# A change to a kernel

A Trainium2 kernel in raw Bass for eight cores. Each change is traced through the code before it is run; then its result is given, and at the end why.

## The inputs

From the reference program:

~~~python
kernel_name = 'mk_audio_tower_d4_tok_audfeat2048_r4_dd8985'
~~~

The reference program's inputs, by name, type and shape, before any split over the cores:

~~~text
x: float32 [64, 750, 1]
L0_tok_W: float32 [512, 128]
L0_tok_b: float32 [512]
L0_attn_wq: float32 [2048, 512]
L0_attn_wk: float32 [512, 512]
L0_attn_wv: float32 [512, 512]
L0_attn_wo: float32 [512, 2048]
L0_attn_wq_s: float32 [2048, 512]
L0_attn_wk_s: float32 [512, 512]
L0_attn_wv_s: float32 [512, 512]
L0_attn_wo_s: float32 [512, 2048]
L0_ffn_attn_norm_w: float32 [512]
L0_ffn_q_w: float32 [2048, 512]
L0_ffn_k_w: float32 [512, 512]
L0_ffn_v_w: float32 [512, 512]
L0_ffn_o_w: float32 [512, 2048]
L0_ffn_q_norm_w: float32 [128]
L0_ffn_k_norm_w: float32 [128]
L0_ffn_ffn_norm_w: float32 [512]
L0_ffn_gate_w: float32 [8, 512]
L0_ffn_wg: float32 [8, 352, 512]
L0_ffn_wu: float32 [8, 352, 512]
L0_ffn_wd: float32 [8, 512, 352]
L1_attn_W_dq: float32 [512, 256]
L1_attn_W_uq: float32 [256, 448]
L1_attn_W_qr: float32 [256, 64]
L1_attn_W_dkv: float32 [512, 341]
L1_attn_W_ukv: float32 [341, 960]
L1_attn_W_kr: float32 [512, 64]
L1_attn_W_o: float32 [512, 512]
L1_attn_q_ln_w: float32 [256]
L1_attn_q_ln_b: float32 [256]
L1_attn_kv_ln_w: float32 [341]
L1_attn_kv_ln_b: float32 [341]
L1_ffn_w_fc: float32 [2048, 512]
L1_ffn_w_proj: float32 [512, 2048]
L2_attn_Wq: float32 [512, 512]
L2_attn_Wk: float32 [128, 512]
L2_attn_Wv: float32 [128, 512]
L2_attn_Wo: float32 [512, 512]
L2_ffn_w_gate_up: float32 [4096, 512]
L2_ffn_w_proj: float32 [512, 2048]
L3_attn_gamma: float32 [512]
L3_attn_w_qkv: float32 [512, 1536]
L3_attn_w_out: float32 [1024, 512]
L3_ffn_gate_w: float32 [1408, 512]
L3_ffn_up_w: float32 [1408, 512]
L3_ffn_down_w: float32 [512, 1408]
L3_ffn_gate_s: float32 [1408]
L3_ffn_up_s: float32 [1408]
L3_ffn_down_s: float32 [512]
~~~

## The kernel

This version passes the check below. Parts that the changes do not touch are left out, as marked.

~~~python
# ... lines 1 to 3 stand in the diff
from concourse import mybir
F32, BF16, F16 = mybir.dt.float32, mybir.dt.bfloat16, mybir.dt.float16
I32, U16, I16, U8 = mybir.dt.int32, mybir.dt.uint16, mybir.dt.int16, mybir.dt.uint8
F8 = mybir.dt.float8e4
ALU, ACT, AX = mybir.AluOpType, mybir.ActivationFunctionType, mybir.AxisListType.X
P = 128
CORES = 8
SEQS, SEQ, D = 64, 10, 512
SPT = SEQS // CORES
T = SPT * SEQ
KC = D // P
SLAB = 2048
RING = 5
GROUP = 64
JOBW = 2048
# ... lines 19 to 27 stand in the diff
HALF = JOBW // 2
BYTE_UNIT = 2.0 ** -9
EXPERTS, EXPERT_I = 8, 352
# ... lines 31 to 33 left out
ATTN = {
    "L0a": dict(d=64, dp=64, heads=32, kv=8, theta=500000.0, causal=True),
    "L0f": dict(d=128, dp=128, heads=16, kv=4, theta=1000000.0, causal=True),
    "L1": dict(d=32, dp=32, heads=16, kv=16, theta=10000.0, causal=True),
    "L2": dict(d=16, dp=32, heads=32, kv=8, theta=10000.0, causal=False),
    "L3": dict(d=64, dp=64, heads=16, kv=4, theta=10000.0, causal=True),
# ... lines 40 to 49 left out
    return list(range(n)), [kv(h) for h in range(n)]
# ... lines 51 to 53 left out
    def __init__(self, sem):
        self.sem, self.total = sem, 0
    def mark(self, n=1):
        self.total += n
        return self.sem, self.total
class Buffer:
    def __init__(self, ap):
        self.ap, self.free, self.pending = ap, None, None
class Ring:
    def __init__(self, buffers):
        self.buffers, self.at = buffers, 0
    def next(self):
        b = self.buffers[self.at % len(self.buffers)]
        self.at += 1
        return b
def bc(ap, axis, n):
    a = ap.unsqueeze(axis)
    shape = list(a.shape)
    shape[axis] = n
    return a.broadcast_to(shape)
def build(nc, ins, out):
    with ExitStack() as ctx:
        def sb(name, shape, dt=F32):
# ... lines 77 to 122 left out
        ident = consts["ident"]
# ... lines 124 to 137 stand in the diff
        consts_in = signal("consts_in")
        slab_in = [signal(f"slab_in{i}") for i in range(RING)]
        nat_in = [signal(f"nat_in{i}") for i in range(3)]
        stored = {n: [signal(f"stored_{n}_{i}") for i in range(4)] for n in stores}
# ... lines 142 to 148 left out
        rowed = signal("rowed")
# ... lines 150 to 165 left out
        summed = signal("summed")
# ... lines 167 to 185 left out
        q_turned = signal("q_turned")
        q_copied = signal("q_copied")
# ... lines 188 to 190 left out
        t_meant = signal("t_meant")
# ... lines 192 to 198 stand in the diff
        full_bufs = Ring([Buffer(r) for r in full])
# ... lines 200 to 205 left out
        g_bufs, u_bufs, hidT_bufs = (Ring([Buffer(b) for b in bufs]) for bufs in (hid_g, hid_u, hidT))
        slab_list, other_loads = [], []
        class Slab:
            def __init__(self, src, after=None):
# ... lines 210 to 215 left out
                slab_list.append(self)
# ... lines 217 to 223 stand in the diff
            def pool(self, e): pass
            def late_act(self, e): pass
            def late_dve(self, e): pass
# ... lines 227 to 245 stand in the diff
                self.loaded = signal("vectors_in" + (names or ("_l3",))[0])
# ... lines 247 to 279 left out
        class Norm:
            def __init__(self, src, width, dst, written, kind="ln", vectors=None, eps2=None, in_place=False, at=0,
# ... lines 282 to 287 left out
                self.normed = normed.mark()
# ... lines 289 to 295 stand in the diff
                emit(turn)
                self.ready = turn.copied
        class NormRows(Step):
            def __init__(self, n):
                self.n = n
# ... lines 301 to 351 left out
                e.wait_ge(*n.normed)
# ... lines 353 to 359 stand in the diff
                n = self.n
                e.wait_ge(*n.normed)
                if self.bank_free:
                    e.wait_ge(*self.bank_free)
# ... lines 364 to 374 left out
        class Rows(Step):
# ... lines 376 to 391 left out
            def pe(self, e):
# ... lines 393 to 396 left out
                if self.bank_free:
                    e.wait_ge(*self.bank_free)
                for src, depth, w, c, n in self.parts:
                    kw = widths(depth)
                    for k, kn in enumerate(kw):
                        i = e.matmul(self.bank[0:T, c:c + n], src[0:kn, k, :], w[0:kn, k, :],
                                     start=(k == 0), stop=(k == len(kw) - 1))
                i.then_inc(rowed.sem, 1)
            def late_act(self, e):
                if self.row_free:
                    e.wait_ge(*self.row_free)
                e.wait_ge(*self.done)
                e.copy(self.row.ap[:, 0:self.width], self.bank[0:T, 0:self.width]).then_inc(rows_copied.sem, 1)
# ... lines 410 to 478 left out
# ... lines 479 to 485 stand in the diff
                    heads.rows.row.free = self.turned
# ... lines 487 to 497 left out
            def late_act(self, e):
                h = self.h
                e.wait_ge(*self.turned)
                e.copy(h.dst[:, 0:h.nk, :], turn_bank.ap[:, 0:h.nk * T].rearrange("p (k t) -> p k t", k=h.nk)
                       ).then_inc(heads_copied.sem, 1)
        class Values(Step):
# ... lines 504 to 511 left out
            def pool(self, e):
                if self.pad:
                    e.wait_ge(*self.done)
                    v = vbuf[:, 0:self.n // self.d * self.dp].rearrange("p (n j) -> p n j", j=self.dp)
                    e.memset(v[:, :, self.d:self.dp], 0.0).then_inc(padded.sem, 1)
            def pe(self, e):
                e.wait_ge(*self.ready)
                e.wait_ge(*self.slab.arrived)
                if self.bank_free:
                    e.wait_ge(*self.bank_free)
                kw, w = widths(self.depth), self.slab.by_depth(self.n)
                for k, kn in enumerate(kw):
                    i = e.matmul(self.bank[0:T, 0:self.n], self.src[0:kn, k, :], w[0:kn, k, :],
                                 start=(k == 0), stop=(k == len(kw) - 1))
                i.then_inc(rowed.sem, 1)
            def late_act(self, e):
                e.wait_ge(*self.done)
                o = vbuf[:, 0:self.n // self.d * self.dp].rearrange("p (n j) -> p n j", j=self.dp)[:, :, 0:self.d]
                e.copy(o, self.bank[0:T, 0:self.n].rearrange("p (n j) -> p n j", j=self.d)
# ... lines 531 to 540 stand in the diff
                c = compact_bufs.next()
                self.c_buf, self.c, self.c_free = c, c.ap, c.free
                self.centred, self.exped = centred.mark(), exped.mark()
            def pe(self, e):
                e.wait_ge(*self.qr)
# ... lines 546 to 564 left out
                    e.tensor_tensor(masked[n][:, :, :], s["bank"][0:T, 0:4 * T].rearrange("p (h k) -> p h k", h=4),
                                    bc(consts["block"][:, :], 1, 4), ALU.mult).then_inc(scores_read.sem, 1)
# ... lines 567 to 585 left out
            def __init__(self, sc):
                self.sc = sc
            def act(self, e):
                self.sc.exp(e)
# ... lines 590 to 613 left out
        class Turn(Step):
            def __init__(self, sc):
                self.sc, self.quads = sc, []
# ... lines 617 to 623 stand in the diff
                sc.full_buf.free = self.quads[-1]["turned"]
            def pe(self, e):
                e.wait_ge(*self.sc.expanded)
# ... lines 627 to 632 left out
            def late_act(self, e):
                if self.g_free:
                    e.wait_ge(*self.g_free)
                for n, s in enumerate(self.quads):
                    e.wait_ge(*s["turned"])
                    e.copy(self.g[:, 4 * n:4 * n + 4, :], s["bank"][0:T, 0:4 * T].rearrange("p (h k) -> p h k", h=4)
                           ).then_inc(probs_copied.sem, 1)
# ... lines 640 to 646 stand in the diff
# ... lines 647 to 659 left out
            def late_act(self, e):
                e.wait_ge(*self.mixed)
                p0, p1 = self.part
                e.copy(oT[p0:p1, self.o0:self.o0 + 4, :], mix_bank.ap[p0:p1, 0:4 * T].rearrange("p (c t) -> p c t", c=4)
                       ).then_inc(mix_copied.sem, 1)
# ... lines 665 to 676 left out
        def attend(items, kr, vr):
            sc, sm, tu, n = {}, {}, {}, len(items)
            for i in range(n + 3):
# ... lines 680 to 683 left out
                if 1 <= i < n + 1:
# ... lines 685 to 691 stand in the diff
                    emit(tu[i - 2])
                if i >= 3:
# ... lines 694 to 700 stand in the diff
                    steps.append(Late(m))
            return m.copied
        class Project(Step):
            def __init__(self, slab, at, last, ready, dst):
                self.slab, self.at, self.last, self.ready, self.dst = slab, at, last, ready, dst
                self.bank, self.bank_free = acc_bank.ap, acc_bank.free if at == 0 else None
                self.done = slab.read = (added if last else downed).mark()
                if last:
                    self.summed = acc_bank.free = summed.mark()
            def pe(self, e):
                e.wait_ge(*self.ready)
                e.wait_ge(*self.slab.arrived)
                if self.bank_free:
                    e.wait_ge(*self.bank_free)
                for c in range(4):
                    i = e.matmul(self.bank[0:T, :], oT[:, self.at + c, :], self.slab.by_depth(D)[:, c, :],
                                 start=(self.at + c == 0), stop=(self.last and c == 3))
                i.then_inc(self.done[0], 1)
            def late_dve(self, e):
                if self.last:
                    e.wait_ge(*self.done)
                    e.tensor_tensor(self.dst[:, :], self.bank[0:T, :], self.dst[:, :], ALU.add).then_inc(summed.sem, 1)
                    e.wait_ge(*self.summed)
# ... lines 724 to 728 left out
        def rows_of(jobs):
            made, heads, results = [], {}, {}
            for t in range(len(jobs) + 2):
                if t < len(jobs):
                    made.append(emit(jobs[t][0]()))
                    if jobs[t][1] is None:
                        results[t] = (made[t].copied, made[t].pad)
# ... lines 736 to 742 stand in the diff
# ... lines 743 to 799 left out
            def late_act(self, e):
                e.wait_ge(*self.centred)
                e.activation(probs8[:, 0, :], probs8[:, 0, :], ACT.Exp).then_inc(exped.sem, 1)
        class Up(Step):
            def __init__(self, kind, c, n, mats, ready):
# ... lines 805 to 818 left out
                for (slab, _), u in zip(mats, self.upped):
                    slab.read = u
            def pe(self, e):
                e.wait_ge(*self.ready)
                for bank, free, done, (slab, w) in zip(self.banks, self.frees, self.upped, self.mats):
                    e.wait_ge(*slab.arrived)
                    if free:
                        e.wait_ge(*free)
                    xs = x_parts if self.kind == "silu_rms" else [xT]
                    for k in range(KC):
                        rhs = w(k)
                        o = bank[0:T, 0:self.n]
                        if len(rhs.shape) == 3:
# ... lines 832 to 849 left out
            def late_dve(self, e):
# ... lines 851 to 878 left out
                if self.kind == "silu_rms":
                    e.wait_ge(*self.done)
                    e.bn_stats(stats[:, c, :], self.o).then_inc(in_order.sem, 1)
                    e.wait_ge(*in_order.mark())
# ... lines 883 to 890 stand in the diff
# ... lines 891 to 916 left out
        class Down(Step):
# ... lines 918 to 930 left out
            def pe(self, e):
                e.wait_ge(*self.turn.copied)
                e.wait_ge(*self.slab.arrived)
                if self.bank_free:
                    e.wait_ge(*self.bank_free)
                w, ws = self.slab.by_depth(D), widths(self.up.n)
                if self.turn.parts:
                    e.wait_ge(*self.turn.split)
                xs = self.turn.parts or [self.turn.to.ap]
                for j, n in enumerate(ws):
                    for x in xs:
                        i = e.matmul(acc_bank.ap[0:T, :], x[0:n, j, :], w[0:n, j, :],
                                     start=(self.first and j == 0 and x is xs[0]),
                                     stop=(self.last and j == len(ws) - 1 and x is xs[-1]))
                i.then_inc(added.sem if self.last else downed.sem, 1)
            def late_dve(self, e):
# ... lines 947 to 968 left out
                i.then_inc(summed.sem, 1)
                e.wait_ge(*self.summed)
        def mlp(kind, nchunks, n, ups, down, ready, vectors=None):
            up, turn = {}, {}
            for c in range(nchunks + 2):
# ... lines 974 to 992 stand in the diff
            slab = Slab(w[:, c * KC * n:(c + 1) * KC * n], after)
# ... lines 994 to 997 left out
        class Job:
            def __init__(self, matrix, j):
# ... lines 1000 to 1010 left out
                if self.up:
                    self.load = w[4 * j * P:4 * (j + 1) * P, :].rearrange("(c p) i -> p c i", p=P)
                    self.store = stores[matrix][:, j * JOBW:(j + 1) * JOBW]
# ... lines 1014 to 1021 stand in the diff
                    e.wait_ge(*self.load_free)
                e.dma_start(self.w.rearrange("p (c i) -> p c i", i=D) if self.up else self.w, self.load
                            ).then_inc(self.in_sem, 16)
            def store_view(self, ap):
                return ap if self.up else ap.rearrange("p (c n) -> p c n", n=P)
        jobs = []
# ... lines 1028 to 1031 left out
        by_step = [[w_err[4][:, :].bitcast(BF16)[:, (2 * k + i) * P:(2 * k + i + 1) * P] for i in range(2)] for k in range(16)]
# ... lines 1033 to 1039 stand in the diff
            b = ring.next()
            assert b.pending is None or b.pending.planned
            free, b.pending = b.free, reader
            return b, free
        class Amax(Step):
            def __init__(self, job):
                self.job = job
                job.stat = stat_bufs.next()
                self.done = job.based = q_based.mark()
# ... lines 1049 to 1060 left out
            def __init__(self, job):
                self.job = job
                b = v_bufs.next()
                job.v_buf, job.v, self.free = b, b.ap, b.free
                job.abs_done = q_abs.mark()
            def act(self, e):
                e.wait_ge(*self.job.arrived)
                if self.free:
                    e.wait_ge(*self.free)
                e.activation(self.job.v, self.job.w, ACT.Abs).then_inc(q_abs.sem, 1)
        class Scaled(Step):
            def __init__(self, job):
                self.job = job
                job.scaled = q_scaled.mark()
            def dve(self, e):
                e.wait_ge(*self.job.abs_done)
                v = by_group(self.job.v)
                e.tensor_tensor(v, v, bc(self.job.stat[:, 2, :], 2, GROUP), ALU.mult).then_inc(q_scaled.sem, 1)
        class Steps(Step):
            def __init__(self):
                self.made = [q_stepped.mark(2) for _ in by_step]
            def pool(self, e):
                e.wait_ge(*start.first)
                for k, (plus, minus) in enumerate(by_step):
                    n = (FIRST_STEP + k) / BYTE_UNIT
                    e.tensor_scalar(plus, ident[:, :], n, None, ALU.mult).then_inc(q_stepped.sem, 1)
                    e.tensor_scalar(minus, ident[:, :], -n, None, ALU.mult).then_inc(q_stepped.sem, 1)
        class Candidate:
# ... lines 1089 to 1095 stand in the diff
                b = r_bufs.next()
                c.r_buf, c.r, self.free = b, b.ap, b.free
                c.placed = q_placed.mark()
            def act(self, e):
                c = self.c
                e.wait_ge(*c.job.scaled)
                if self.free:
                    e.wait_ge(*self.free)
                e.activation(c.r, c.job.v, ACT.Relu, bias=QMAX, scale=-1.0 / c.n).then_inc(q_placed.sem, 1)
        class Differ(Step):
# ... lines 1106 to 1112 stand in the diff
                    c.r_buf.free = c.job.v_buf.free = c.differed[1]
# ... lines 1114 to 1137 left out
        class Squared(Step):
            def __init__(self, c):
                self.c = c
# ... lines 1141 to 1150 stand in the diff
                    e.wait_ge(*self.free)
                for half in range(2):
                    e.wait_ge(*c.differed[half])
# ... lines 1154 to 1172 left out
            def __init__(self, job):
                self.job = job
                job.chosen = q_chosen.mark()
                job.errs_buf.free = job.chosen
# ... lines 1177 to 1194 left out
        class Dequant(Step):
            def __init__(self, job):
                self.job = job
                b = q_bufs.next()
                self.q, self.free = b.ap, b.free
                job.done = b.free = q_done.mark()
            def dve(self, e):
# ... lines 1202 to 1207 left out
                e.tensor_scalar(q, q, QMAX, -QMAX, ALU.min, ALU.max).then_inc(in_order.sem, 1)
# ... lines 1209 to 1234 stand in the diff
                    e.wait_ge(*self.bank_free)
# ... lines 1236 to 1247 left out
            def __init__(self, aps, holders):
                self.holders, self.free = holders, None
                self.w, self.mag, self.sign, self.more = [
                    ap[:, :] if ap.dtype == BF16 else ap[:, :].bitcast(BF16)[:, i * JOBW:(i + 1) * JOBW]
                    for ap in aps for i in range(1 if ap.dtype == BF16 else 2)]
# ... lines 1253 to 1259 left out
            def __init__(self, job):
                job.set = sets.next()
                self.job = job
                self.free = [job.set.free] if job.set.free else [b.free for b in job.set.holders if b.free]
                job.narrow = job.buf.free = t_narrow.mark()
# ... lines 1265 to 1273 left out
            def __init__(self, job):
                self.job = job
                job.split = t_split.mark()
            def dve(self, e):
                s = self.job.set
                e.wait_ge(*self.job.narrow)
                e.tensor_scalar(s.sign.bitcast(U16), s.w.bitcast(U16), 0x8000, None, ALU.bitwise_and).then_inc(t_split.sem, 1)
        class FoldMagnitude(Step):
            planned = False
            def __init__(self, job):
                self.job = job
                self.bank, self.bank_free = take_bank(mean_banks, self)
# ... lines 1286 to 1295 stand in the diff
                    e.wait_ge(*self.bank_free)
# ... lines 1297 to 1316 left out
            def __init__(self, job, part):
                self.job, self.part = job, part
                if part == 2:
                    job.done = q_done.mark()
# ... lines 1321 to 1335 left out
            def pe(self, e):
                e.wait_ge(*self.first)
            act = pe
            def dve(self, e):
                self.pe(e)
                e.tensor_copy(ident16[:, :], ident[:, :]).then_inc(ident_set.sem, 1)
        class Constants(Step):
            def pe(self, e):
                e.wait_ge(*self.consts)
                e.wait_ge(*self.ident)
# ... lines 1346 to 1401 stand in the diff
            period = 3
            for s in range(period * len(todo) + 7):
                for turn in late:
                    turn.late()
                late = []
                for j in range(len(todo)):
                    at = s - period * j
                    if at == 0:
                        narrow = Narrow(jobs[INT5_JOBS + j])
                        steps.append(narrow)
                        if j + 2 < len(todo):
                            narrow.next_job = Job(*todo[j + 2])
                    elif at == 1:
                        steps.append(Magnitude(jobs[INT5_JOBS + j]))
                    elif at == 2:
                        late.append(FoldMagnitude(jobs[INT5_JOBS + j]))
                    elif 4 <= at < 7:
                        steps.append(Third(jobs[INT5_JOBS + j], at - 4))
                    elif 7 <= at < 9:
# ... lines 1421 to 1449 stand in the diff
            def late_dve(self, e):
# ... lines 1451 to 1460 stand in the diff
        written = attention("L0a", 4, 8, n, h)
        n = Norm(h[:, :], D, xT, written, "ln_rms", vec, 1e-6)
        written = attention("L0f", 4, 4, n, side, nk=4, qw=(vec.at[1], vec.arrived), kw=(vec.at[2], vec.arrived))
# ... lines 1464 to 1466 left out
        written = mlp("moe", EXPERTS, EXPERT_I, lambda c: [plain_slab(ins[w], c, EXPERT_I) for w in ("moe_g", "moe_u")],
                      lambda c: Slab(ins["moe_d"][:, c * 3 * D:(c + 1) * 3 * D]), n)
# ... lines 1469 to 1482 left out
        kr, vr, qr = rows_of([(l1_keys, lambda r: Heads("L1", r, kT, 2, rotated)),
                              value_rows("L1", "L1_uv", ckvT, 341, D, n_kv.ready),
# ... lines 1485 to 1492 stand in the diff
        n = Norm(h[:, :], D, xT, written)
        written = attention("L2", 2, 16, n, h, c=256, ck=128)
        n = Norm(h[:, :], D, xT, written, by_group=True)
        class SplitX(Step):
            def late_dve(self, e):
                e.wait_ge(*self.normed)
# ... lines 1499 to 1512 stand in the diff
# ... lines 1513 to 1518 left out
        written = attention("L3", 2, 8, n, h, ck=256, nk=4)
# ... lines 1520 to 1526 left out
# ... lines 1527 to 1532 stand in the diff
# ... lines 1533 to 1536 left out
        def _(sp):
# ... lines 1538 to 1557 left out
            for n in stores:
                for s in stored[n]:
                    if s.total:
# ... lines 1561 to 1579 stand in the diff
    own = np.arange(T)
# ... lines 1581 to 1608 left out
    order, _ = head_order("L0a")
# ... lines 1610 to 1629 left out
    order, _ = head_order("L2")
# ... lines 1631 to 1646 left out
def kernel(**inputs):
# ... lines 1648 to 1651 left out
    ins = {n: nc.dram_tensor("in_" + n, a.shape, mybir.dt.from_np(a.dtype), kind="ExternalInput").ap()
# ... lines 1653 to 1657 left out
~~~

## The check

Each version is built for the chip and then run in the instruction-level simulator with its race detector on. The run must end, and the outputs must be finite and agree with the reference within bounds. A version can fail by a data race, a semaphore race, a deadlock, NaN or inf, wrong values, a read of memory that it has not written, or a refusal by the build. The simulator fills memory that was never written with NaN and refuses most reads of bytes that still belong to an earlier tile.

## Change 1, to the kernel above

~~~diff
--- before.py
+++ after.py
@@ -1,3 +1,4 @@
+import itertools
 from contextlib import ExitStack
 import numpy as np
 import concourse.bass as bass
@@ -19,9 +20,7 @@
 JG = JOBW // GROUP
 INT5_JOBS = 8
 QMAX = 15.0
-PACE, HOP, MLP_FILL = 1.3, 1.4, 2.8
-TERNARY_PACE = 1.7
-FIRST_UNITS = 6
+ORDER = {"pe": [], "act": [], "dve": []}
 SHRINKS = np.linspace(0.4, 1.0, 16)
 FIRST_STEP, STEPS_PER_UNIT = 10, 25.0
 DIFFER_AT, SQUARE_AT, SUM_AT = 1, 2, 3
@@ -124,14 +123,14 @@
         banks = [Buffer(ctx.enter_context(nc.psum_tensor(f"bank{i}", [P, 512], F32))) for i in range(4)]
         halves = [ctx.enter_context(nc.psum_tensor(f"half{i}", [P, HALF], F32)) for i in range(2)]
         banks += [Buffer(half[:, i * 512:(i + 1) * 512]) for half in halves for i in range(2)]
-        searching = [True]
         row_banks = Ring(banks[0:2])
         turn_bank = banks[2]
-        score_rings = {True: Ring(banks[0:2]), False: Ring(banks[3:5])}
+        score_rings = {name: Ring(banks[3:5] if name in ("L2", "L3") else banks[0:2]) for name in ATTN}
         mix_bank = banks[2]
         acc_bank = banks[3]
-        up_banks, more_up_banks = Ring(banks[0:2]), Ring([banks[i] for i in (0, 1, 5, 6)])
-        hid_rings = {True: Ring([banks[2]]), False: Ring([banks[2], banks[4]])}
+        up_banks, more_up_banks = Ring(banks[0:2]), Ring([banks[i] for i in (0, 1, 4, 5)])
+        hid_rings = {"moe": Ring([banks[2]]), "relu2": Ring([banks[2], banks[4]]), "silu_rms": Ring([banks[2]]),
+                     "scaled": Ring([banks[2], banks[6]])}
         stores = {n: nc.dram_tensor(n + "_store", [P, c * D], dt, kind="Internal").ap()[:, :]
                   for n, c, dt in (("L1_fc", 16, F32), ("L1_pr", 16, F32), ("L2_gu", 32, BF16), ("L2_dn", 16, BF16))}
         first_in = signal("first_in")
@@ -192,7 +191,7 @@
         x_split = signal("x_split")
         hid_split = signal("hid_split")
         out_stored = signal("out_stored")
-        steps = []
+        steps, quant = [], []
         row_bufs = Ring([Buffer(r) for r in rows])
         out_bufs = Ring([Buffer(r) for r in row_out])
         tmp_bufs = Ring([Buffer(r) for r in row_tmp])
@@ -217,7 +216,6 @@
             def by_depth(self, n):
                 return self.ap.rearrange("p (k n) -> p k n", n=n)
         class Step:
-            planned = False
             def pe(self, e): pass
             def act(self, e): pass
             def dve(self, e): pass
@@ -227,19 +225,12 @@
         class Late(Step):
             def __init__(self, step):
                 self.step = step
-                step.planned = True
             def act(self, e):
                 self.step.late_act(e)
             def dve(self, e):
                 self.step.late_dve(e)
-        def take_turn(step, bank):
-            if bank.pending and not bank.pending.planned:
-                bank.pending.late()
-            bank.pending = step
-        def emit(step, us=None):
-            steps.append(step)
-            fill(HOP if us is None else us)
-            steps.append(Late(step))
+        def emit(step):
+            steps.extend([step, Late(step)])
             return step
         class Vectors:
             def __init__(self, *names, pairs=None, after=()):
@@ -289,7 +280,6 @@
                 if vectors:
                     vec_buf.free = self.normed
                 steps.append(NormRows(self))
-                fill(HOP)
                 turn = NormTurn(self)
                 if not in_place:
                     norm_buf.free = turn.turned
@@ -353,7 +343,6 @@
         class NormTurn(Step):
             def __init__(self, n):
                 self.n = n
-                take_turn(self, turn_bank)
                 self.bank_free, self.turned, self.copied = turn_bank.free, normed_turned.mark(), x_copied.mark()
                 turn_bank.free = self.copied
             def pe(self, e):
@@ -479,7 +468,6 @@
         class HeadsTurn(Step):
             def __init__(self, heads):
                 self.h = heads
-                take_turn(self, turn_bank)
                 self.bank_free, self.turned, self.copied = turn_bank.free, heads_turned.mark(), heads_copied.mark()
                 turn_bank.free = self.copied
                 if heads.in_place:
@@ -531,10 +519,10 @@
                        ).then_inc(v_copied.sem, 1)
         class Scores(Step):
             def __init__(self, name, heads, q, qr, kr):
-                self.a, self.heads, self.q, self.qr, self.kr = ATTN[name], heads, q, qr, kr
+                self.name, self.a, self.heads, self.q, self.qr, self.kr = name, ATTN[name], heads, q, qr, kr
                 self.quads = []
                 for _ in range(0, len(heads), 4):
-                    b = score_rings[searching[0]].next()
+                    b = score_rings[name].next()
                     s = dict(bank=b.ap, bank_free=b.free, scored=scored.mark(), read=scores_read.mark())
                     b.free = s["read"]
                     self.quads.append(s)
@@ -617,7 +605,7 @@
                 g = fullT_bufs.next()
                 self.g_buf, self.g, self.g_free = g, g.ap, g.free
                 for _ in sc.quads:
-                    b = score_rings[searching[0]].next()
+                    b = score_rings[sc.sc.name].next()
                     s = dict(bank=b.ap, bank_free=b.free, turned=probs_turned.mark(), copied=probs_copied.mark())
                     b.free = s["copied"]
                     self.quads.append(s)
@@ -640,7 +628,6 @@
         class Mix(Step):
             def __init__(self, name, turn, heads, o0, part, vready):
                 self.a, self.turn, self.heads, self.o0, self.part, self.vready = ATTN[name], turn, heads, o0, part, vready
-                take_turn(self, mix_bank)
                 self.bank_free, self.mixed, self.copied = mix_bank.free, mixed.mark(), mix_copied.mark()
                 mix_bank.free = self.copied
                 turn.g_buf.free = self.mixed
@@ -685,7 +672,6 @@
                     sm[i - 1] = Softmax(sc[i - 1])
                     steps.append(sm[i - 1])
                 if i < n:
-                    fill(HOP)
                     steps.append(Late(sc[i]))
                 if 2 <= i < n + 2:
                     tu[i - 2] = Turn(sm[i - 2])
@@ -694,7 +680,6 @@
                     name, hs, ms, o, part, q, qr = items[i - 3]
                     m = Mix(name, tu[i - 3], ms, o, part, vr)
                     steps.append(m)
-                fill(HOP)
                 if i < n:
                     steps.append(Exp(sc[i]))
                 if i >= 3:
@@ -736,7 +721,6 @@
                 if 1 <= t <= len(jobs) and jobs[t - 1][1]:
                     heads[t - 1] = jobs[t - 1][1](made[t - 1])
                     steps.append(heads[t - 1])
-                    fill(HOP / 2)
                 if t - 2 in heads:
                     results[t - 2] = emit(HeadsTurn(heads[t - 2])).copied
             return [results[t] for t in range(len(jobs))]
@@ -883,8 +867,7 @@
         class HidTurn(Step):
             def __init__(self, up):
                 self.up = up
-                b, self.to = hid_rings[searching[0]].next(), hidT_bufs.next()
-                take_turn(self, b)
+                b, self.to = hid_rings[up.kind].next(), hidT_bufs.next()
                 self.bank, self.bank_free, self.turned, self.copied = b.ap, b.free, hid_turned.mark(), hid_copied.mark()
                 self.to_free = self.to.free
                 b.free = self.copied
@@ -974,19 +957,16 @@
                 if c < nchunks:
                     up[c] = Up(kind, c, n, ups(c), ready.ready)
                     steps.append(up[c])
-                    fill(MLP_FILL)
                 if 1 <= c <= nchunks:
                     turn[c - 1] = HidTurn(up[c - 1])
                     steps.append(turn[c - 1])
                 if c < nchunks:
                     steps.append(Late(up[c]))
                 if 1 <= c <= nchunks:
-                    fill(HOP)
                     steps.append(Late(turn[c - 1]))
                 if c >= 2:
                     dn = Down(turn[c - 2], down(c - 2), c == nchunks + 1, vectors if c == nchunks + 1 else None)
                     steps.append(dn)
-                    fill(MLP_FILL / 2)
             steps.append(Late(dn))
             return dn.summed
         def plain_slab(w, c, n, after=None):
@@ -1014,8 +994,8 @@
                 else:
                     self.load = w[j * P:(j + 1) * P, :]
                     self.store = stores[matrix].rearrange("p (c n) -> p c n", n=D)[:, :, j * P:(j + 1) * P]
-                self.slab_at = len(slab_list)
-                if n < INT5_JOBS + 2:
+                self.slab_at = (0, 2, 5)[n] if n < 3 else None
+                if n < 3:
                     other_loads.append(self)
             def start_load(self, e):
                 if self.load_free:
@@ -1033,7 +1013,8 @@
         v_bufs = Ring([Buffer(w[:, :]) for w in w_ratio])
         err_bufs = Ring([Buffer(w[:, :, :]) for w in errs])
         stat_bufs = Ring([w for w in gstat])
-        mean_banks, late_turn_banks = Ring(banks[5:7]), Ring(banks[7:8])
+        mean_banks, turned_banks = Ring(banks[6:7]), Ring(banks[7:8])
+        half_free = [None, None]
         def by_group(ap):
             return ap.rearrange("p (g i) -> p g i", i=GROUP)
         def take_bank(ring, reader):
@@ -1089,7 +1070,6 @@
             def __init__(self, job, k, before):
                 self.job, self.k, self.n = job, k, FIRST_STEP + k
                 self.before = before
-                self.last = k == 15 and job.number == INT5_JOBS - 1
         class Place(Step):
             def __init__(self, c):
                 self.c = c
@@ -1106,7 +1086,7 @@
             def __init__(self, c):
                 self.c = c
                 c.differed = [q_differed.mark(), q_differed.mark()]
-                self.read = c.before.squared if c.before else [None, None]
+                self.read = list(half_free)
                 if c.k:
                     c.before.r_buf.free = c.differed[1]
                 if c.k == 15:
@@ -1141,10 +1121,7 @@
                 b = d_bufs.next()
                 c.d_buf, c.d, self.free = b, b.ap, b.free
                 c.squared = [q_sq.mark(), q_sq.mark()]
-                if c.last:
-                    searching[0] = False
-                    for i in range(4):
-                        banks[4 + i].free = c.squared[i // 2]
+                half_free[:] = c.squared
             def act(self, e):
                 c = self.c
                 if self.free:
@@ -1209,26 +1186,49 @@
                 e.wait_ge(*in_order.mark())
                 e.tensor_tensor(by_group(job.w), by_group(q), bc(job.stat[:, 0, :], 2, GROUP), ALU.mult
                                 ).then_inc(q_done.sem, 1)
+        class TurnHalf(Step):
+            def __init__(self, job, half):
+                self.job, self.half, self.read = job, half, half_free[half]
+                self.turned, self.copied = q_turned.mark(), q_copied.mark()
+                half_free[half] = self.copied
+                if half:
+                    self.stored = stored[job.matrix][job.number % 4].mark(16)
+                    job.buf.free = self.stored
+            def pe(self, e):
+                e.wait_ge(*self.job.done)
+                e.wait_ge(*self.read)
+                for i in range(0, HALF, P):
+                    c = self.half * HALF + i
+                    t = e.transpose(halves[self.half][:, i:i + P], self.job.w[:, c:c + P], ident[:, :])
+                t.then_inc(q_turned.sem, 1)
+            def late_act(self, e):
+                e.wait_ge(*self.turned)
+                e.copy(self.job.w[:, self.half * HALF:(self.half + 1) * HALF], halves[self.half][:, :]
+                       ).then_inc(q_copied.sem, 1)
+                if self.half:
+                    e.wait_ge(*self.copied)
+                    e.dma_start(self.job.store, self.job.store_view(self.job.w)).then_inc(self.stored[0], 16)
+        class JobLoad(Step):
+            def __init__(self, job):
+                self.job = job
+            def act(self, e):
+                self.job.start_load(e)
         class TurnWeights(Step):
             planned = False
             def __init__(self, job, part, parts, src, dst, dt, idn):
                 self.job, self.part, self.parts, self.src, self.dst, self.idn = job, part, parts, src, dst, idn
-                if searching[0]:
-                    take_turn(self, turn_bank)
-                    self.bank, self.bank_free = turn_bank, turn_bank.free
-                else:
-                    self.bank, self.bank_free = take_bank(late_turn_banks, self)
+                self.bank, self.bank_free = take_bank(turned_banks, self)
                 self.view = self.bank.ap if dt == F32 else self.bank.ap.bitcast(dt)
                 self.width = JOBW // parts
                 self.turned, self.copied = q_turned.mark(), q_copied.mark()
                 self.bank.free = self.copied
                 if part == parts - 1:
                     self.stored = stored[job.matrix][job.number % 4].mark(16)
-                    (job.set if job.set else job.buf).free = self.stored
-                steps.append(self)
+                    job.set.free = self.stored
+                quant.append(self)
             def late(self):
-                if not self.planned:
-                    steps.append(Late(self))
+                self.planned = True
+                quant.append(Late(self))
             def pe(self, e):
                 e.wait_ge(*self.job.done)
                 if self.bank_free:
@@ -1286,10 +1286,10 @@
                 self.folded, job.meant = t_folded.mark(), t_meant.mark()
                 self.bank.free = job.meant
                 job.stat = stat_bufs.next()
-                steps.append(self)
+                quant.append(self)
             def late(self):
                 self.planned = True
-                steps.append(Late(self))
+                quant.append(Late(self))
             def pe(self, e):
                 e.wait_ge(*self.job.split)
                 if self.bank_free:
@@ -1346,56 +1346,62 @@
             act = dve = pool = pe
         start, constants = Start(), Constants()
         constants.ident = ident_set.mark()
-        steps.append(start)
         step_weights = Steps()
-        steps.append(step_weights)
         def int5_units():
             todo = [(m, j) for m in ("L1_fc", "L1_pr") for j in range(4)]
             coming = todo + [("L2_gu", j) for j in range(2)]
-            made, cands, turns, turn = jobs, [], [], None
-            Job(*todo[0])
+            made, cands, load = jobs, [], []
+            for job in todo[0:3]:
+                Job(*job)
             get = lambda i: cands[i] if 0 <= i < len(cands) else None
-            total, s = 16 * len(todo), -7
-            while s < total + SUM_AT + 24 or turns or turn:
-                if turn:
-                    turn.late()
-                    turn = None
+            total = 16 * len(todo)
+            for s in range(-7, total + SUM_AT + 6):
                 for j in range(len(todo)):
                     at = s - 16 * j
-                    if at == -15 and 1 <= j < 3:
-                        Job(*todo[j])
                     if at == -7:
-                        steps.append(Amax(made[j]))
+                        quant.append(Amax(made[j]))
                     elif at == -5:
-                        steps.append(Magnitudes(made[j]))
+                        quant.append(Magnitudes(made[j]))
                     elif at == -4:
-                        steps.append(Scaled(made[j]))
+                        quant.append(Scaled(made[j]))
                     elif at == 15 + SUM_AT + 1:
-                        steps.append(Choose(made[j]))
+                        quant.append(Choose(made[j]))
                     elif at == 15 + SUM_AT + 2:
-                        steps.append(Dequant(made[j]))
-                        turns += [(made[j], part) for part in range(4)]
-                if turns and (not searching[0] or not turn_bank.pending or turn_bank.pending.planned):
-                    job, part = turns.pop(0)
-                    turn = TurnWeights(job, part, 4, job.w, job.w, F32, ident)
-                    if part == 3 and job.number + 3 < len(coming):
-                        Job(*coming[job.number + 3])
+                        quant.append(Dequant(made[j]))
+                if s == 10:
+                    quant.append(constants)
+                if load and load[0][0] == s:
+                    quant.append(JobLoad(Job(*load.pop(0)[1])))
                 if 0 <= s < total:
                     cands.append(Candidate(made[s // 16], s % 16, get(s - 1)))
                 c = get(s - SUM_AT)
                 if c:
-                    steps.append(Sum(c))
+                    quant.append(Sum(c))
                 c = get(s - SQUARE_AT)
                 if c:
-                    steps.append(Squared(c))
+                    quant.append(Squared(c))
+                turns = []
+                at = s - DIFFER_AT
+                if at % 16 == 0 and 2 <= at // 16 <= len(todo):
+                    turns = [TurnHalf(made[at // 16 - 2], half) for half in range(2)]
+                elif s == total + SUM_AT + 3:
+                    turns = [TurnHalf(made[-1], half) for half in range(2)]
+                if turns:
+                    quant.extend([*turns, Late(turns[0])])
+                    number = turns[0].job.number + 3
+                    if number < len(coming):
+                        load.append((s + 2, coming[number]))
                 c = get(s - DIFFER_AT)
                 if c:
-                    steps.append(Differ(c))
+                    quant.append(Differ(c))
                 c = get(s)
                 if c:
-                    steps.append(Place(c))
+                    quant.append(Place(c))
+                if turns:
+                    quant.append(Late(turns[1]))
                 yield s
-                s += 1
+            for i in range(4):
+                banks[4 + i].free = half_free[i // 2]
         def ternary_units():
             todo = [(m, j) for m, n in (("L2_gu", 8), ("L2_dn", 4)) for j in range(n)]
             late = []
@@ -1421,29 +1427,21 @@
                         job = jobs[INT5_JOBS + j]
                         late.append(TurnWeights(job, at - 7, 2, job.set.mag, job.set.sign, BF16, ident16))
                 yield
-        def quant_units():
-            ternary = ternary_units()
-            for s in int5_units():
-                if s > 16 * INT5_JOBS + SUM_AT + 1:
-                    next(ternary, None)
-                yield
-            pace[0] = TERNARY_PACE
-            yield from ternary
         def complete(matrix):
-            n = {"L1_fc": 4, "L1_pr": 4, "L2_gu": 8, "L2_dn": 4}[matrix]
-            if sum(s.total for s in stored[matrix]) == 16 * n:
-                return [(s.sem, s.total) for s in stored[matrix]]
-        due, pace = [0.0], [PACE]
-        def fill(us):
-            due[0] += us / pace[0]
-            while due[0] >= 1:
-                due[0] -= 1
-                next(units, None)
-        units = quant_units()
+            return [(s.sem, s.total) for s in stored[matrix]]
+        embedded = summed.mark()
+        v_bufs.buffers[1].free = embedded
+        quant.append(step_weights)
+        ternary = ternary_units()
+        for s in int5_units():
+            if s > 16 * INT5_JOBS + SUM_AT + 1:
+                next(ternary)
+        for _ in ternary:
+            pass
         class Embed(Step):
             def __init__(self):
                 b = row_banks.next()
-                self.bank, self.done, self.read = b.ap, rowed.mark(), summed.mark()
+                self.bank, self.done, self.read = b.ap, rowed.mark(), embedded
                 b.free = self.read
             def pe(self, e):
                 e.matmul(self.bank[0:T, :], xT[:, 0, :], tok_w[:, :], start=True, stop=True).then_inc(rowed.sem, 1)
@@ -1451,10 +1449,7 @@
                 e.wait_ge(*self.done)
                 e.tensor_tensor(h[:, :], self.bank[0:T, :], tok_b[:, :], ALU.add).then_inc(summed.sem, 1)
                 e.wait_ge(*self.read)
-        for _ in range(FIRST_UNITS):
-            next(units)
         written = emit(Embed()).read
-        v_bufs.buffers[1].free = written
         n = Norm(h[:, :], D, xT, written)
         steps.append(constants)
         vec = Vectors("v_attn_norm", "v_qn", "v_kn")
@@ -1485,8 +1480,6 @@
                               (l1_queries, lambda r: Heads("L1", r, qT[0], 2, rotated))])
         written = project("L1_wo", 4, attend(attention_items("L1", 0, qT[0], qr), kr, vr), h)
         n = Norm(h[:, :], D, xT, written)
-        while not complete("L1_pr"):
-            fill(PACE)
         fc_done, pr_done = complete("L1_fc"), complete("L1_pr")
         written = mlp("relu2", 4, MLP_CHUNK, lambda c: [quantised_slab(stores["L1_fc"], c, 0, fc_done)],
                       lambda c: Slab(stores["L1_pr"][:, c * SLAB:(c + 1) * SLAB], pr_done), n)
@@ -1499,14 +1492,10 @@
                 split(e, xT[:, :, :], [p[:, :, :] for p in x_parts], split_rest[:, :, :], self.done)
         sx = SplitX()
         sx.done, sx.normed = x_split.mark(), n.ready
-        while not complete("L2_gu"):
-            fill(PACE)
         steps.append(Late(sx))
         n.ready = sx.done
         gu_done = complete("L2_gu")
         def l2_down(c):
-            while not complete("L2_dn"):
-                fill(PACE)
             return Slab(stores["L2_dn"][:, c * SLAB:(c + 1) * SLAB], complete("L2_dn"))
         vec = Vectors("v_gamma")
         written = mlp("silu_rms", 4, MLP_CHUNK,
@@ -1527,6 +1516,12 @@
         const_loads += [(gate_w[:, :], ins["gate_w"])]
         start.first = first_in.mark(16 * len(first_loads))
         constants.consts = consts_in.mark(16 * len(const_loads))
+        def in_turns(runs):
+            threads = [iter(steps), iter(quant)]
+            for i, run in enumerate(runs):
+                yield from itertools.islice(threads[i % 2], run)
+            for thread in threads:
+                yield from thread
         block = ctx.enter_context(nc.Block())
         def load_vectors(sp, v):
             for after in v.after:
@@ -1561,19 +1556,23 @@
                         sp.wait_ge(s.sem, s.total)
         @block.tensor
         def _(pe):
-            for s in steps:
+            start.pe(pe)
+            for s in in_turns(ORDER['pe']):
                 s.pe(pe)
         @block.scalar
         def _(act):
-            for s in steps:
+            start.act(act)
+            for s in in_turns(ORDER['act']):
                 s.act(act)
         @block.vector
         def _(dve):
-            for s in steps:
+            start.dve(dve)
+            for s in in_turns(ORDER['dve']):
                 s.dve(dve)
         @block.gpsimd
         def _(pool):
-            for s in steps:
+            start.pool(pool)
+            for s in in_turns([0, len(quant)]):
                 s.pool(pool)
 def tables():
     c = {"c_ident": np.eye(P, dtype=np.float32)}
~~~

### Trace

1. The diff in order.
- `itertools` is imported; `PACE`, `HOP`, `MLP_FILL`, `TERNARY_PACE` and `FIRST_UNITS` go; `ORDER = {"pe": [], "act": [], "dve": []}` comes.
- `searching` goes. Score rings go by name (banks 3, 4 for L2/L3, else 0, 1), and so do hid rings (2; 2 and 4; 2; 2 and 6). `more_up_banks` becomes 0, 1, 4, 5.
- A second list `quant` stands beside `steps`. `take_turn` and every `fill` go from Norm, Heads, Mix, attend, rows_of and mlp.
- `slab_at` becomes (0, 2, 5) for three jobs; `mean_banks` is bank 6, `turned_banks` is bank 7, and `half_free` is new.
- `Differ.read` and `Squared` use `half_free`. `TurnHalf` (halves 0 and 1, `q_turned`, `q_copied`, `stored`) and `JobLoad` (DMA on ACT) are new.
- TurnWeights, FoldMagnitude and the int5 loop append to `quant`. Quant is now planned before any main step, and `embedded` is marked early.
- The `while not complete(...)` loops go. `in_turns` merges the two lists on PE, ACT and DVE; Pool gets `[0, len(quant)]`.

2. Bank map. `banks[0:4]` are single. `banks += ... for half in halves for i in range(2)` makes banks 4, 5 half 0 and banks 6, 7 half 1. The `more_up_banks` and hid entries 4, 5 and 6 are therefore search banks. Their `free` is set by `banks[4 + i].free = half_free[i // 2]` at the end of `int5_units`, which runs before the main steps are built. A main step taking bank 4 waits for a quant event (a later ternary reader may own bank 6 or 7). That orders the data, but it makes main steps depend on quant steps.

3. TurnHalf by hand. At s = 33, `at` = 32 and `at // 16` = 2, giving `made[0]`. Its Dequant comes at 15 + 3 + 2 = 20, so `job.done` precedes it in the list. `half_free` then holds the squared marks of candidate s-1 = 32, created earlier in the same iteration, so `wait_ge(*self.read)` gets a tuple, not None. Differ of candidate 32 is built next and takes the `q_copied` marks. Middle trip s = 65: `at` = 64, `made[2]`. Last in the series s = 129: 128 // 16 = 8, `made[6]`. `made[7]` comes at s = 128 + 3 + 3 = 134, and its Dequant at 112 + 20 = 132. Eight jobs are all turned. Operands are legal: PE transposes fp32 128x128 into PSUM, and ACT copies PSUM to SBUF before the DMA, which waits for `self.copied`.

4. Is the lost ownership of bank 6 a hazard at the seam? `next(ternary)` runs for s = 132..136, and `FoldMagnitude` of ternary job 0 is built at ternary s = 2, after int5 s = 134. `take_bank(mean_banks, self)` then gives bank 6 with `free` still None, because the assignment to banks 4 to 7 comes only after the int5 loop. TurnHalf half 1 of `made[-1]` wrote that bank just before, and ACT reads it in `late_act`. FoldMagnitude on PE waits for `job.split` and skips the missing `bank_free`. The printed lines give no direct wait on `q_copied`. Narrow's lines are left out, so an indirect order through the narrow/split chain cannot be settled. This is a possible PSUM race, if execution reaches it.

5. What order do the engines see? `in_turns(ORDER['pe'])` receives `[]`. `for i, run in enumerate(runs)` makes no trip; `for thread in threads: yield from thread` then gives all of `steps`, then all of `quant`. ACT and DVE get the same. Pool takes 0 of `steps`, all of `quant`, then `steps`. Could a left-out line fill ORDER? Those lines are the same before the change, when the name did not exist, and no printed line writes to it. The lists stay empty.

6. Does the early part run? `start` is called first on all four. `start.dve` increments `ident_set`, and `constants.pe` waits for it and for `consts_in`. The constants object also appears in both lists; its waits have already been met when it repeats. Embed's DVE add increments `summed` to the first mark, `embedded`. Banks 0 to 3 serve the L0 and L1 attention and the moe hid, so no quant dependence is visible there.

7. First main step that needs quant. `fc_done = complete("L1_fc")` is now the list of `(s.sem, s.total)` from `stored["L1_fc"]`: four jobs, one on each semaphore, total 16 each. `quantised_slab(stores["L1_fc"], c, 0, fc_done)` passes it as `Slab(..., after)`. The SP loader lines are left out, but `after` names semaphores that must reach 16 before the slab is read from DRAM. `L1_pr` is treated the same through `pr_done`. Who increments them? Only `TurnHalf.late_act` does, through `e.dma_start(self.job.store, ...).then_inc(self.stored[0], 16)`. It is carried by `Late(turns[...])` in `quant`, so on ACT it lies behind every element of `steps`.

8. Trip through relu2, c = 0. `Up.pe` does `e.wait_ge(*slab.arrived)`, so PE waits for SP. SP waits for `stored_L1_fc` at 16. ACT must finish `steps`, including the late parts of relu2, L2 and L3, before TurnHalf. ACT's `HeadsTurn.late_act` and `Mix.late_act` for L2 wait for PE results, and PE is still at Up 0. DVE's `late_dve` for later projections waits for `added` from PE. The cycle is PE → SP → ACT quant → ACT main → PE.

9. Can Pool break the cycle? Pool starts with quant, but the stores are issued by ACT, and TurnHalf's PE transposes are behind PE's own steps. Even without the `after` wait, HidTurn for relu2 takes bank 4 from `[banks[2], banks[4]]` at c = 1. Its `bank_free` is the half 0 `q_copied` mark, again reached only in ACT's quant list. A second, independent cycle follows.

10. Was this ordering carried by removed code? Formerly `fill(...)` and `while not complete("L1_pr"): fill(PACE)` put the quant steps into `steps` before the MLP. Those are gone, and empty ORDER lists put nothing in their place.

11. Weighing. The seam at bank 6 is possible only and lies in quant work that PE, ACT and DVE never begin. The circular wait at the relu2 MLP is met on every schedule. No printed operand is refused by the build. The forecast is that the run stops in a deadlock around the first L1_fc slab.

Verdict before the run: it deadlocks (chance of passing: 2 in 100).

### Result

The version was refused by the build.

~~~text
ValueError: only gpsimd can initiate dmas that cast (dtypes that differ, or float32r to float32r), but attempted to cast in_=AP(tensor=SBTensorHandle(name='w_nat2', shape=VecI64([128, 2048]), dtype=dt.float32, base_partition=0, manual_sbuf_range=None, manual_base_name=None, donated_from=None), offset=0, ap=[[2048, 128], [1, 2048]], const_val=None, runtime_checks=(), dep_tracking_offset=None) to out=AP(tensor=DRamTensorHandle(name='L2_gu_store', shape=VecI64([128, 16384]), dtype=dt.bfloat16, base_partition=0, manual_sbuf_range=None, manual_base_name=None, donated_from=None), offset=4096, ap=[[16384, 128], [1, 2048]], const_val=None, runtime_checks=(), dep_tracking_offset=None)
  line 1562, in build: @block.scalar
  line 1566, in _: s.act(act)
  line 229, in act: self.step.late_act(e)
  line 1210, in late_act: e.dma_start(self.job.store, self.job.store_view(self.job.w)).then_inc(self.stored[0], 16)
~~~

## Trying a fix

The refusal names ACT storing `w_nat2`, float32, to bfloat16 `L2_gu_store` at offset 4096 = 2 * 2048: L2_gu job 2. The change's `TurnHalf(made[-1], half)` sets it off. `made` is `jobs`. After the unit of s = 133, `next(ternary)` plans `Narrow`, which appends `Job(*todo[2])`, so at s = 134 `made[-1]` is job 10, not 7. The index must be fixed by `len(todo)`. Two faults hide behind it. Steps 7 to 9 hold: empty `ORDER` lists put the stores behind their consumers, so a default order must finish `quant` first, after Embed and `constants`. The bank 6 owner is also set too late, and then overwrites job 8's `meant`; it belongs where the last halves are turned.

~~~diff
--- before.py
+++ after.py
@@ -1386,5 +1386,7 @@
                     turns = [TurnHalf(made[at // 16 - 2], half) for half in range(2)]
                 elif s == total + SUM_AT + 3:
-                    turns = [TurnHalf(made[-1], half) for half in range(2)]
+                    turns = [TurnHalf(made[len(todo) - 1], half) for half in range(2)]
+                    for i in range(4):
+                        banks[4 + i].free = half_free[i // 2]
                 if turns:
                     quant.extend([*turns, Late(turns[0])])
@@ -1401,6 +1403,4 @@
                     quant.append(Late(turns[1]))
                 yield s
-            for i in range(4):
-                banks[4 + i].free = half_free[i // 2]
         def ternary_units():
             todo = [(m, j) for m, n in (("L2_gu", 8), ("L2_dn", 4)) for j in range(n)]
@@ -1519,5 +1519,5 @@
         def in_turns(runs):
             threads = [iter(steps), iter(quant)]
-            for i, run in enumerate(runs):
+            for i, run in enumerate(runs or [steps.index(constants) + 1, len(quant)]):
                 yield from itertools.islice(threads[i % 2], run)
             for thread in threads:
~~~

Job 7 is float32 in a float32 store, so the cast goes. PE, ACT and DVE share one order: Embed, which `quant` needs, the first norm, `constants`, all of `quant`, then the consumers of its stores and banks. Bank 6 passes from the copied half to job 8, then to job 9. The risks are left-out SP lines, which must load job 2 before a slab that waits for the main steps, and DVE and Pool code that the refusal kept from being built. Chance of passing: 77 in 100.

The patched version deadlocked.

~~~text
DeadlockException: Deadlock detected!
simulate(): machine quiescent with 17 timeline(s) still parked — deadlock:
  Core 0: ACT waits for an instruction of its own.
  Core 0: ACT is stuck at I-3797 (EventSemaphore, just before kernel.py:1269): nat_in2 (Sem109) is 16 and must be >= 48. ACT I-3803 (DMACopy, kernel.py:1003) would add 16, but comes 6 instructions after this wait, on the same engine; 6 more instructions would add to it.
  Core 0: SP is stuck at I-83 (DMACopy, kernel.py:1547): rowed (Sem133) is 1 and must be >= 2. PE I-2310 (Matmult, kernel.py:391) would add 1, but comes 1484 instruction
~~~

### A second try, on top of the first

The first try's cast repair holds, but its order fell short; a slip that it overlooked now shows. `ternary_units` runs before Embed is planned. The change moved `FoldMagnitude` and `TurnWeights` to `quant`, but `Narrow`, `Magnitude` and `Third` still go to `steps`. They stand ahead of `constants`, inside the first run. ACT likely stops in job 8's Narrow, wanting `nat_in2` at 48. Job 2 gave the 16; the `JobLoad` steps of jobs 5 and 8 stand behind in `quant`. I-3803, 6 instructions on, is then the `next_job` load. SP wants `rowed` at 2, past Embed's 1, from PE I-2310, which also comes later; the message is cut there. All three ternary kinds must join `quant`, which restores their order with the folds and turns.

~~~diff
--- before.py
+++ after.py
@@ -1415,13 +1415,13 @@
                     if at == 0:
                         narrow = Narrow(jobs[INT5_JOBS + j])
-                        steps.append(narrow)
+                        quant.append(narrow)
                         if j + 2 < len(todo):
                             narrow.next_job = Job(*todo[j + 2])
                     elif at == 1:
-                        steps.append(Magnitude(jobs[INT5_JOBS + j]))
+                        quant.append(Magnitude(jobs[INT5_JOBS + j]))
                     elif at == 2:
                         late.append(FoldMagnitude(jobs[INT5_JOBS + j]))
                     elif 4 <= at < 7:
-                        steps.append(Third(jobs[INT5_JOBS + j], at - 4))
+                        quant.append(Third(jobs[INT5_JOBS + j], at - 4))
                     elif 7 <= at < 9:
                         job = jobs[INT5_JOBS + j]
~~~

`steps` now begins with Embed, and the first run ends at `constants`. In `quant` each Narrow follows the load of its job, and each fold follows its Magnitude, as in the passing version. `nat_in2` at 16 shows that job 2 is loaded although SP waits for `rowed`, so that risk is gone. What remains is a race at the seam between the int5 and ternary stages, or between main and quantiser buffers in left-out lines. Chance of passing: 84 in 100.

The patched version passed the check.

The run confirms the cast and order repairs together, not on a chip. The bank 6 move had no run alone. More order than needed: the empty `ORDER` remains, so the overlap after `constants` is given up. "must finish `quant` first" is too strong: consumers need their own stores and banks. "Steps 7 to 9 hold" is false: the stall came earlier, and job 7 stored nothing. Try 1's "Two faults hide behind it" is short by one: the ternary steps left in `steps` were a third, and with them its shared order did not begin with Embed. Try 2 guessed at Narrow's left-out lines.

## Why change 1 failed

The deciding rule is in the message and in the Trainium skill's page on DMA: only a DMA issued from GpSimd may cast, and `TurnHalf` stores from ACT. Job 7 goes to the F32 `L1_pr_store`, so its turn needs no cast; with `made[-1]` it was never turned. Before the change, the Dequant branch put `made[j]` itself into `turns`, so a growing list could not change the job.

The second fault follows from engines that run their lists in order: a wait cannot be met when the step that raises its semaphore stands behind it on the same engine. Before the change the first ten jobs, jobs 8 and 9 among them, all went to `other_loads`, and no `JobLoad` step stood in ACT's list.

On a chip. The build refuses this version, so no program exists and nothing reaches a chip.

The trace in hindsight. Step 3 took `made[-1]` for `made[7]` without counting the list. `made, cands, load = jobs, [], []`, the ten-entry `coming` and the ternary `Job(*todo[j + 2])` showed eleven entries, so "Eight jobs are all turned" is false. The legality check looked at the copy but not at the dtypes of `stores`, so step 11's "No printed operand is refused by the build" is false too. Step 3 also misnames the candidate at s = 33: `get(s - SQUARE_AT)` with `SQUARE_AT` = 2 gives candidate 31, so `half_free` holds its squared marks, not those of 32; the wait still gets a tuple.

Step 4 starts ternary at 132; `s > 132` gives 133 to 136. Its missing `bank_free` for bank 6 is real in the plan, but no run tested it alone. The patched version sets `banks[4 + i].free` at 134, before `FoldMagnitude` is built at 135.

Step 5 reads the empty `ORDER` rightly. Step 6 overlooked `steps.append(narrow)`: `Narrow`, `Magnitude` and `Third` stood in `steps` ahead of Embed. The first try's run deadlocked before the main steps past Embed, so the cycles of steps 8 and 9 were not reached, and step 11's "met on every schedule" is false. Step 7's "`L1_pr` is treated the same" is false in this version: the total of job 7's semaphore stays 0, so `pr_done` asks nothing for it. Step 9's bank 4 goes to chunk 1, whose `HidTurn` is built in trip c = 2; trip c = 1 takes bank 2 for chunk 0. The build's refusal comes before any of these.

To carry over. When a change indexes a shared list with `[-1]` while interleaved generators append to it, count the list's length at that exact iteration. Then check the chosen item's source and destination dtypes against the engine that issues its DMA. When a change splits one list of steps in two, check every append, so that no engine meets a wait ahead of the only step of its own that can satisfy it, a load or any other.
